# New DRAM scratch layouts and staging of queries, keys and position windows, with a regrouped score accumulation

A Trainium2 kernel in raw Bass, reviewed for correctness before it was run.

## The reference

~~~python
import numpy as np
import jax
import jax.numpy as jnp
def _softmax(x, axis=-1):
    return jax.nn.softmax(x, axis=axis)
def _gelu(x):
    return jax.nn.gelu(x, approximate=True)
def _silu(x):
    return jax.nn.silu(x)
def _sigmoid(x):
    return jax.nn.sigmoid(x)
def _layernorm(x, axis=-1, eps=1e-05):
    m = jnp.mean(x, axis=axis, keepdims=True)
    v = jnp.var(x, axis=axis, keepdims=True)
    return (x - m) / jnp.sqrt(v + eps)
def _scatter_add(tgt, idx, src, axis=0):
    return tgt.at[idx].add(src)
def _segment_sum(src, seg, n):
    return jax.ops.segment_sum(src, seg, n)
kernel_name = 'mk_macaron_d1_jaxref_r8_5af665'
def setup_inputs(seed: int=0):
    np.random.seed(seed)
    _w = jnp.asarray
    def _L0_attn_setup():
        import jax, jax.numpy as jnp
        import numpy as np
        EMBED_DIM = 128
        NUM_HEADS = 16
        HEAD_DIM = EMBED_DIM // NUM_HEADS
        def _sinusoid_pos_emb(seq_len, dim):
            pos = jnp.arange(seq_len, dtype=jnp.float32)
            idx = jnp.arange(dim // 2, dtype=jnp.float32)
            inv_freq = 1.0 / 10000.0 ** (2.0 * idx / dim)
            ang = pos[:, None] * inv_freq[None, :]
            return jnp.concatenate([jnp.sin(ang), jnp.cos(ang)], axis=-1)
        def _relative_shift(x):
            b, h, s, _ = x.shape
            x = jnp.pad(x, ((0, 0), (0, 0), (0, 0), (1, 0)))
            x = x.reshape(b, h, s + 1, s)
            return x[:, :, 1:, :].reshape(b, h, s, s)
        key = jax.random.key(seed)
        ks = jax.random.split(key, 12)
        D = EMBED_DIM
        sc = 1.0 / np.sqrt(D)
        inp = {'x': jax.random.normal(ks[0], (2, 256, D), dtype=jnp.float32)}
        for i, name in enumerate(['Wq', 'Wk', 'Wv', 'Wp', 'Wo']):
            inp[name] = jax.random.normal(ks[1 + i], (D, D), dtype=jnp.float32) * sc
            inp['b' + name[1].lower()] = jnp.zeros((D,), dtype=jnp.float32)
        inp['u'] = jax.random.normal(ks[6], (1, NUM_HEADS, 1, HEAD_DIM), dtype=jnp.float32) * 0.05
        inp['v'] = jax.random.normal(ks[7], (1, NUM_HEADS, 1, HEAD_DIM), dtype=jnp.float32) * 0.05
        return inp
    _L0_attn_in = _L0_attn_setup()
    def _L0_ffn_setup():
        import jax, jax.numpy as jnp
        import numpy as np
        LN_EPS = 1e-05
        def layer_norm(x, g, b):
            mu = jnp.mean(x, axis=-1, keepdims=True)
            var = jnp.mean(jnp.square(x - mu), axis=-1, keepdims=True)
            return (x - mu) * jax.lax.rsqrt(var + LN_EPS) * g + b
        def ternary_quant(w):
            scale = 1.0 / jnp.clip(jnp.mean(jnp.abs(w)), 1e-05)
            wq = jnp.clip(jnp.round(w * scale), -1.0, 1.0) / scale
            return w + jax.lax.stop_gradient(wq - w)
        key = jax.random.key(seed)
        ks = jax.random.split(key, 3)
        dim, hidden = (128, 512)
        B, S = (8, 128)
        x = jax.random.normal(ks[0], (B, S, dim), dtype=jnp.float32)
        w1 = jax.random.normal(ks[1], (hidden, dim), dtype=jnp.float32) * 0.02
        w2 = jax.random.normal(ks[2], (dim, hidden), dtype=jnp.float32) * 0.02
        return {'x': x, 'ln1_g': jnp.ones((dim,), jnp.float32), 'ln1_b': jnp.zeros((dim,), jnp.float32), 'w1': w1, 'b1': jnp.zeros((hidden,), jnp.float32), 'ln2_g': jnp.ones((hidden,), jnp.float32), 'ln2_b': jnp.zeros((hidden,), jnp.float32), 'w2': w2, 'b2': jnp.zeros((dim,), jnp.float32)}
    _L0_ffn_in = _L0_ffn_setup()
    _d = {'L0_attn_x': _L0_attn_in['x'], 'L0_attn_Wq': _L0_attn_in['Wq'], 'L0_attn_bq': _L0_attn_in['bq'], 'L0_attn_Wk': _L0_attn_in['Wk'], 'L0_attn_bk': _L0_attn_in['bk'], 'L0_attn_Wv': _L0_attn_in['Wv'], 'L0_attn_bv': _L0_attn_in['bv'], 'L0_attn_Wp': _L0_attn_in['Wp'], 'L0_attn_bp': _L0_attn_in['bp'], 'L0_attn_Wo': _L0_attn_in['Wo'], 'L0_attn_bo': _L0_attn_in['bo'], 'L0_attn_u': _L0_attn_in['u'], 'L0_attn_v': _L0_attn_in['v'], 'L0_ffn_ln1_g': _L0_ffn_in['ln1_g'], 'L0_ffn_ln1_b': _L0_ffn_in['ln1_b'], 'L0_ffn_w1': _L0_ffn_in['w1'], 'L0_ffn_b1': _L0_ffn_in['b1'], 'L0_ffn_ln2_g': _L0_ffn_in['ln2_g'], 'L0_ffn_ln2_b': _L0_ffn_in['ln2_b'], 'L0_ffn_w2': _L0_ffn_in['w2'], 'L0_ffn_b2': _L0_ffn_in['b2']}
    _x0 = _d['L0_attn_x']
    _d['L0_attn_x'] = jax.random.normal(jax.random.fold_in(jax.random.key(seed), 1), (4, 512, 128), dtype=_x0.dtype)
    del _x0
    return _d
def reference(L0_attn_x, L0_attn_Wq, L0_attn_bq, L0_attn_Wk, L0_attn_bk, L0_attn_Wv, L0_attn_bv, L0_attn_Wp, L0_attn_bp, L0_attn_Wo, L0_attn_bo, L0_attn_u, L0_attn_v, L0_ffn_ln1_g, L0_ffn_ln1_b, L0_ffn_w1, L0_ffn_b1, L0_ffn_ln2_g, L0_ffn_ln2_b, L0_ffn_w2, L0_ffn_b2):
    def _L0_attn_ref(x, Wq, bq, Wk, bk, Wv, bv, Wp, bp, Wo, bo, u, v):
        import jax, jax.numpy as jnp
        import numpy as np
        EMBED_DIM = 128
        NUM_HEADS = 16
        HEAD_DIM = EMBED_DIM // NUM_HEADS
        def _sinusoid_pos_emb(seq_len, dim):
            pos = jnp.arange(seq_len, dtype=jnp.float32)
            idx = jnp.arange(dim // 2, dtype=jnp.float32)
            inv_freq = 1.0 / 10000.0 ** (2.0 * idx / dim)
            ang = pos[:, None] * inv_freq[None, :]
            return jnp.concatenate([jnp.sin(ang), jnp.cos(ang)], axis=-1)
        def _relative_shift(x):
            b, h, s, _ = x.shape
            x = jnp.pad(x, ((0, 0), (0, 0), (0, 0), (1, 0)))
            x = x.reshape(b, h, s + 1, s)
            return x[:, :, 1:, :].reshape(b, h, s, s)
        B, S, D = x.shape
        H, P = (NUM_HEADS, HEAD_DIM)
        def heads(t):
            return t.reshape(B, S, H, P).transpose(0, 2, 1, 3)
        q = heads(x @ Wq + bq)
        k = heads(x @ Wk + bk)
        val = heads(x @ Wv + bv)
        pos = _sinusoid_pos_emb(S, D) @ Wp + bp
        pos = pos.reshape(S, H, P).transpose(1, 0, 2)
        content_score = jnp.einsum('bhsp,bhtp->bhst', q + u, k)
        pos_score = jnp.einsum('bhsp,htp->bhst', q + v, pos)
        pos_score = _relative_shift(pos_score)
        score = (content_score + pos_score) / jnp.sqrt(jnp.float32(P))
        weights = jax.nn.softmax(score, axis=-1)
        out = jnp.einsum('bhst,bhtp->bhsp', weights, val)
        out = out.transpose(0, 2, 1, 3).reshape(B, S, D)
        return out @ Wo + bo
    def _L0_ffn_ref(x, ln1_g, ln1_b, w1, b1, ln2_g, ln2_b, w2, b2):
        import jax, jax.numpy as jnp
        import numpy as np
        LN_EPS = 1e-05
        def layer_norm(x, g, b):
            mu = jnp.mean(x, axis=-1, keepdims=True)
            var = jnp.mean(jnp.square(x - mu), axis=-1, keepdims=True)
            return (x - mu) * jax.lax.rsqrt(var + LN_EPS) * g + b
        def ternary_quant(w):
            scale = 1.0 / jnp.clip(jnp.mean(jnp.abs(w)), 1e-05)
            wq = jnp.clip(jnp.round(w * scale), -1.0, 1.0) / scale
            return w + jax.lax.stop_gradient(wq - w)
        h = layer_norm(x, ln1_g, ln1_b)
        h = jnp.einsum('bsd,hd->bsh', h, ternary_quant(w1)) + b1
        h = jax.nn.gelu(h, approximate=False)
        h = layer_norm(h, ln2_g, ln2_b)
        out = jnp.einsum('bsh,dh->bsd', h, ternary_quant(w2)) + b2
        return out
    x = L0_attn_x
    x = x + 0.5 * _L0_ffn_ref(_layernorm(x, axis=-1), L0_ffn_ln1_g, L0_ffn_ln1_b, L0_ffn_w1, L0_ffn_b1, L0_ffn_ln2_g, L0_ffn_ln2_b, L0_ffn_w2, L0_ffn_b2)
    x = x + _L0_attn_ref(_layernorm(x, axis=-1), L0_attn_Wq, L0_attn_bq, L0_attn_Wk, L0_attn_bk, L0_attn_Wv, L0_attn_bv, L0_attn_Wp, L0_attn_bp, L0_attn_Wo, L0_attn_bo, L0_attn_u, L0_attn_v)
    x = x + 0.5 * _L0_ffn_ref(_layernorm(x, axis=-1), L0_ffn_ln1_g, L0_ffn_ln1_b, L0_ffn_w1, L0_ffn_b1, L0_ffn_ln2_g, L0_ffn_ln2_b, L0_ffn_w2, L0_ffn_b2)
    return x
_drawn_inputs = setup_inputs
def setup_inputs(seed=0):
    import zlib
    import numpy as np
    out = dict(_drawn_inputs(seed))
    spreads = {'L0_attn_bq': (0.0, 0.717),
     'L0_attn_bk': (0.0, 0.8),
     'L0_attn_bv': (0.0, 0.1),
     'L0_attn_bp': (0.0, 0.8),
     'L0_attn_bo': (0.0, 0.1),
     'L0_ffn_ln1_g': (1.0, 0.2),
     'L0_ffn_ln1_b': (0.0, 0.275),
     'L0_ffn_b1': (0.0, 0.1),
     'L0_ffn_ln2_g': (1.0, 0.2),
     'L0_ffn_ln2_b': (0.0, 0.284),
     'L0_ffn_b2': (0.0, 0.1)}
    factors = {'L0_attn_u': 8.0, 'L0_attn_v': 8.0}
    for name, (base, spread) in spreads.items():
        noise = np.random.default_rng([zlib.crc32(name.encode()), seed]).standard_normal(out[name].shape)
        drawn = base * np.exp(spread * noise) if base else spread * noise
        out[name] = jnp.asarray(drawn.astype(out[name].dtype))
    for name, factor in factors.items():
        out[name] = (out[name] * factor).astype(out[name].dtype)
    return out
~~~

## The kernel before

This version passed the check below.

Parts that the change does not touch are left out, as marked.

~~~python
from contextlib import ExitStack
import numpy as np
import concourse.bass as bass
from concourse import mybir
F32 = mybir.dt.float32
F16 = mybir.dt.float16
U32 = mybir.dt.uint32
ALU = mybir.AluOpType
ACT = mybir.ActivationFunctionType
AX = mybir.AxisListType
B, S, D = 4, 512, 128
H, HP = 16, 8
HID = 512
NT = B * S // 128
HC = HID // 128
NI = 8
NQ = S // 4 // NI
NG = S // NI
KB = S // 32
EPS = 1e-5
SCALE = float(HP) ** -0.5
NP = NQ // 2
ZW = 2 * S - NI
ZB0 = S - NI + 2
STEPS = (27, 22)
TURN_STEPS = ({1: 1, 4: 2, 8: 3}, {0: 1, 3: 2, 6: 3})
XHAT1_STEPS = {12: 0, 16: 1, 19: 2, 22: 3}
TURN1_STEPS = {14: 0, 18: 1, 20: 2, 23: 3}
QK_STEPS = {17: 0, 20: 1, 22: 2, 24: 3}
QK_BANKS = ((0, 1), (0, 1), (4, 5), (0, 1))
VW = S + S // NI
V_GROUPS = 4 * B
V_EARLY = 6
LOADS_FIRST = 6
LOADS = 16
def macaron_kernel(nc, ins, out):
    x_d, w12_d, vectors_d, rows_d, wqkv_d, wo_d, wp_emb_d, ident_d = ins
    qs_dram = nc.dram_tensor("qs_scratch", (D, 2, 3, B * S), F16, kind="Internal").ap()
    qc_dram = nc.dram_tensor("qc_scratch", (D, 4, B * S), F16, kind="Internal").ap()
    kc_dram = nc.dram_tensor("kc_scratch", (D, 4, B, S), F16, kind="Internal").ap()
    z_dram = nc.dram_tensor("z_scratch", (D, 2, 3, 2 * S), F16, kind="Internal").ap()
    at_dram = nc.dram_tensor("attn_scratch", (H, HP, 16, 128), F32, kind="Internal").ap()
    with ExitStack() as ctx:
        def sb(name, shape, dt=F32):
            return ctx.enter_context(nc.sbuf_tensor(name, shape, dt))
        def sem(name):
            return ctx.enter_context(nc.semaphore(name))
        x = sb("x", [128, NT, D])
        xT = sb("xT", [128, B * S])
        xh = sb("xh", [128, 4, D])
        ident = sb("ident", [128, 128])
        ones = sb("ones", [128, 128])
        w1T = sb("w1T", [128, HID], F16)
        w2c = sb("w2c", [128, HC, D + 1])
        mean16 = sb("mean16", [128, 1], F16)
        half_const = sb("half_const", [128, D])
        rows = sb("rows", [128, 2, D])
        wo_sb = sb("wo_sb", [128, D])
        vectors = sb("vectors", [128, 20])
        cols = sb("cols", [128, 32])
        minus_half = sb("minus_half", [128, 8])
        stat = sb("stat", [128, 4, 6])
        mv = sb("mv", [128, NT, 2])
        rs = sb("rs", [128, NT])
        gmean = sb("gmean", [128, NT])
        gvar = sb("gvar", [128, NT])
        grs = sb("grs", [128, NT])
        stage_q = sb("stage_q", [128, 2, 3, B * S], F16)
        stage_c = sb("stage_c", [128, 2, B * S], F16)
        stage_k = sb("stage_k", [128, 2, S], F16)
        stage_z = sb("stage_z", [128, 2, 3, ZW], F16)
        probs = sb("probs", [128, 6, S])
        negmax = sb("negmax", [128, 8])
        rowsum = sb("rowsum", [128, H * NQ])
        pT = sb("pT", [128, 2, NQ, S])
        v_rep = sb("v_rep", [128, B * KB, D])
        v_diag = sb("v_diag", [128, 2, B * KB, 4, HP])
        sqsum = sb("sqsum", [128, 512])
        o_sb = sb("o_sb", [128, 2, 128])
        pairs = [ctx.enter_context(nc.psum_tensor(f"pair{i}", [128, 2, 512], F32)) for i in range(4)]
        ps = [pairs[i // 2][:, i % 2, :] for i in range(8)]
        pTf = pT[:, :, :, :].rearrange("p a q s -> p (a q s)")
        wq_sb, wk_sb, wv_sb, wp_sb = (pTf[:, 128 * n:128 * n + 128] for n in range(4))
        embT = pTf[:, 512:1024]
        wq_s = pTf[:, 2048:2176]
        w2g = pTf[:, 2176:2688].rearrange("p (c n) -> p c n", c=HC)
        w2b = pTf[:, 2688:3200].rearrange("p (c n) -> p c n", c=HC)
        pf = pTf[:, 3584:4096]
        half = pTf[:, 4096:8192].bitcast(F16).rearrange("p (a n) -> p a n", a=4)
        uh, ul, kh, kl = (half[:, n, :] for n in range(4))
        vl = pTf[:, 8192:8192 + B * VW // 2].bitcast(F16).rearrange("p (b n) -> p b n", b=B)
        vh = pTf[:, 14336:14336 + B * VW // 2].bitcast(F16).rearrange("p (b n) -> p b n", b=B)
        k_full = pTf[:, 9344:9344 + S]
        zs = pTf[:, 10240:12288].bitcast(F16).rearrange("p (a n) -> p a n", a=4)
        w1_sb = pTf[:, 14336:14848].rearrange("p (c n) -> p c n", c=HC)
        w2_sb = pTf[:, 14848:15360]
        tern = pTf[:, 15360:16384].rearrange("p (a n) -> p a n", a=2)
        tmp_t = pTf[:, 4096:5120].rearrange("p (a n) -> p a n", a=2)
        vrf = v_rep[:, :, :].rearrange("p a n -> p (a n)")
        xT_high, xT_low = (vrf[:, n:n + 1024].bitcast(F16) for n in (0, 1024))
        ge = vrf[:, 2048:6144].rearrange("p (a n) -> p a n", a=8)
        sq = vrf[:, 6144:7680].rearrange("p (a n) -> p a n", a=3)
        sq_high, sq_low = (vrf[:, n:n + 256].bitcast(F16) for n in (7680, 7936))
# ... lines 104 to 193 left out
        out_done = sem("out_done")
        def x_made(eng, f, t):
            if f == 0:
                eng.wait_ge(x_in[t // 4], 16)
            elif f == 1:
                eng.wait_ge(ff[0]["x_new"], t + 1)
            else:
                eng.wait_ge(x_attn, t // 4 + 1)
        block = ctx.enter_context(nc.Block())
        def sums(m):
# ... lines 204 to 219 left out
            return h * NP + (n - 2) if n >= 3 else h * NP + ((6, 7, 5)[n] + 1 - NP)
        def v_tiles(n):
            return v_rep[:, 4 * n:4 * n + 4, :].rearrange("p a n -> p (a n)")
        SQ0 = 2 * (D + 1) + 2
        def ln_bank(f, g):
            return 6 + g % 2
        def by_row(n, dst, src):
            if n == 0:
                return (dst.rearrange("p (j i g) -> p j i g", j=4, i=NI),
                        src.rearrange("p (j g i) -> p j i g", j=4, i=NI))
            return dst.rearrange("p (i g) -> p i g", i=NI), src.rearrange("p (g i) -> p i g", i=NI)
        def stage_content(eng, h, par, b, done):
            c_rows = qc_dram.rearrange("(h p) t n -> h (p t) n", p=HP)[h]
            dst = stage_c[32 * b:32 * b + 32, par, :].rearrange("r (j b m) -> r j b m", j=4, b=B)[:, :, b]
            src = c_rows[:, b * S:(b + 1) * S].rearrange("r (j m) -> r j m", j=4)
            eng.dma_start(dst, src).then_inc(done, 16)
        def stage_keys(eng, h, par, done):
            k_rows = kc_dram.rearrange("(h p) t b n -> h b (p t) n", p=HP)[h]
            eng.dma_start(stage_k[:, par, :], k_rows).then_inc(done, 16)
        def stage_queries(eng, h, par, done, rows_i=range(NI)):
            q_rows = qs_dram.rearrange("(h p) t k n -> h (p t) k n", p=HP)[h]
            for ii in rows_i:
                i = NI - 1 - ii
                src = q_rows.rearrange("r k (b m) -> r (k b) m", b=B)[:, :, i * NG:(i + 1) * NG]
                dst = stage_q[16 * ii:16 * ii + 16, par, :, :].rearrange(
                    "r k (b m) -> r (k b) m", b=B)[:, :, i * NG:(i + 1) * NG]
                eng.dma_start(dst, src).then_inc(done, 16)
        def rep_ap(view, dims):
            return bass.AP(view.tensor, view.offset, [list(view.ap[0])] + [list(d) for d in dims])
        @block.sync
        def _(sp):
            xv = x_d.rearrange("b (t p) d -> b p t d", p=128)
            for b in range(B):
                sp.dma_start(x[:, 4 * b:4 * b + 4, :], xv[b]).then_inc(x_in[b], 16)
            sp.dma_start(pTf[:, 384:1024], wp_emb_d).then_inc(pos_weights_in, 16)
            sp.dma_start(pTf[:, 0:384], wqkv_d).then_inc(qkv_weights_in, 16)
            sp.dma_start(wo_sb[:, :], wo_d).then_inc(wo_in, 16)
            sp.wait_ge(pos_split, 2)
            for t, kind, src in ((0, 0, 0), (1, 0, 2), (0, 1, 0), (1, 1, 1), (0, 2, 2), (1, 2, 3)):
                sp.dma_start(z_dram[:, t, kind, :], zs[:, src, :]).then_inc(z_out, 16)
            def stage_pos(h, par):
                z_rows = z_dram.rearrange("(h p) t k n -> h (p t) k n", p=HP)[h]
                for kind, lo, hi in ((0, 0, ZW), (1, 0, S), (2, ZB0, ZW)):
                    zr = z_rows[:, kind, :]
                    src = bass.AP(zr.tensor, zr.offset + lo, [[1, NI]] + [list(zr.ap[0])] + [[1, hi - lo]])
                    sp.dma_start(stage_z[:, par, kind, lo:hi], src).then_inc(staged[par], 16)
            sp.wait_ge(z_out, 16 * 6)
            stage_pos(0, 0)
            stage_pos(1, 1)
            for b in range(B):
                c = slice(b * S, (b + 1) * S)
                sp.wait_ge(q_split, 2 * b + 1)
                sp.dma_start(qs_dram[:, :, 1, c], rep_ap(vh[:, b, :], [(0, 2), (1, S)])).then_inc(q_out, 16)
                sp.wait_ge(v_extended, 2 * b + 2)
                sp.dma_start(qs_dram[:, :, 0, c], rep_ap(vl[:, b, :], [(NG, 2), (1, S)])).then_inc(q_out, 16)
                sp.dma_start(qs_dram[:, :, 2, c], rep_ap(vh[:, b, NG:], [(0, 2), (1, S)])).then_inc(q_out, 16)
                sp.wait_ge(q_split, 2 * b + 2)
                for t, src in ((0, uh), (2, ul)):
                    sp.dma_start(qc_dram[:, t:t + 2, c], rep_ap(src[:, c], [(0, 2), (1, S)]))\
                        .then_inc(u_out[b], 16)
                if b < B - 1:
                    sp.wait_ge(k_split, b + 1)
                else:
                    sp.wait_ge(k_split_last, 1)
                for t in (0, 2):
                    sp.dma_start(kc_dram[:, t:t + 2, b, :], rep_ap(kh[:, c], [(B * S, 2), (1, S)]))\
                        .then_inc(k_out, 16)
            sp.wait_ge(q_out, 16 * 3 * B)
            sp.wait_ge(stage_zero, 8)
            stage_queries(sp, 0, 0, staged[0], range(NI - 2))
            sp.wait_ge(k_out, 32 * B)
            stage_keys(sp, 0, 0, staged[0])
            for b in range(B):
                sp.wait_ge(u_out[b], 32)
                stage_content(sp, 1, 1, b, staged[1])
            stage_keys(sp, 1, 1, staged[1])
            stage_queries(sp, 1, 1, staged[1])
            def stage(h, par):
                stage_pos(h, par)
                for b in range(B):
                    stage_content(sp, h, par, b, staged[par])
# ... lines 301 to 316 left out
            def read_o(h):
                sp.dma_start(attnT[HP * h:HP * h + HP, :], at_dram[h]).then_inc(attn_in, 16)
            for h in (H - 4, H - 3):
                send_o(h, h % 2)
# ... lines 321 to 331 left out
                sp.dma_start(ov[t], x[:, t, :]).then_inc(out_done, 16)
            sp.wait_ge(out_done, 16 * NT)
        @block.gpsimd
        def _(pool):
            nc.gpsimd.memset(ones[:, :], 1.0).then_inc(ones_set, 1)
            nc.gpsimd.memset(minus_half[:, :], -0.5).then_inc(ones_set, 1)
            nc.gpsimd.memset(mean16[:, :], 1.0 / HID).then_inc(ones_set, 1)
            nc.gpsimd.memset(w2c[:, :, D:D + 1], 1.0 / HID).then_inc(ones_set, 1)
            pool.wait_ge(ones_set, 4)
            nc.gpsimd.memset(zs[:, :, :].bitcast(U32), 0).then_inc(zs_zero, 1)
            for par in range(2):
                nc.gpsimd.memset(stage_c[:, par, :].bitcast(U32), 0).then_inc(stage_zero, 1)
            nc.gpsimd.memset(stage_q[:, 1, 2, :].bitcast(U32), 0).then_inc(stage_zero, 1)
            nc.gpsimd.memset(v_diag[:, 0, :, :, :], 0.0).then_inc(v_diag_zero, 1)
            def ln_rstd(f, g, groups=1):
                s = ln[f]
                tiles = slice(4 * g, 4 * (g + groups))
                var, r = mv[:, tiles, 1], rs[:, tiles]
                pool.wait_ge(s["mean"], tiles.stop)
                m, a = (1.0, EPS) if f == 1 else (1 + EPS, EPS * EPS)
                nc.gpsimd.tensor_scalar(r, var, m, a, ALU.mult, ALU.add).then_inc(s["rstd0_"], groups)
                pool.wait_ge(s["rstd0_"], g + groups)
                nc.gpsimd.tensor_tensor(r, r, minus_half[:, 0:4 * groups], ALU.pow).then_inc(s["rstd"], groups)
            def ln_low(f, g):
                s = ln[f]
                c = slice(g * 512, (g + 1) * 512)
                pool.wait_ge(s["xT"], 2 * g + 2)
                nc.gpsimd.tensor_tensor(xT_low[:, c], xT[:, c], xT_high[:, c], ALU.subtract)\
                    .then_inc(s["xT_low"], 1)
            def ffn(f):
                s = ff[f]
                for n in range(STEPS[f]):
# ... lines 364 to 368 left out
                    if n % 4 == 2 and g < B:
                        pool.wait_ge(ln[2 * f]["xhat"], 4 * g + 4)
                        if n == 2 and f == 0:
                            pool.wait_ge(const_ready, 1)
                        part = x[:, 4 * g:4 * g + 4, :]
                        nc.gpsimd.tensor_tensor(part, part, rep_ap(half_const[:, :], [(0, 4), (1, D)]), ALU.add)\
                            .then_inc(s["x_const"], 1)
                    g = (n - 8) // 4
                    if n % 4 == 0 and 0 <= g < B:
                        r, v = grs[:, 4 * g:4 * g + 4], gvar[:, 4 * g:4 * g + 4]
                        pool.wait_ge(s["gvar"], g + 1)
                        nc.gpsimd.tensor_scalar(r, v, 0.0, EPS, ALU.max, ALU.add).then_inc(s["gvar_eps"], 1)
                        pool.wait_ge(s["gvar_eps"], g + 1)
                        nc.gpsimd.tensor_tensor(r, r, minus_half[:, 0:4], ALU.pow).then_inc(s["grstd"], 1)
                    if f == 1:
                        continue
                    if n % 4 == 1 and 0 <= (n - 9) // 4 < B:
                        ln_rstd(1, (n - 9) // 4)
                    if n - 1 in QK_STEPS:
                        b = QK_STEPS[n - 1]
                        pool.wait_ge(q_split, 2 * b + 1)
                        nc.gpsimd.tensor_copy(vl[:, b, S:VW], vl[:, b, 1:NG + 1]).then_inc(v_extended, 1)
                        nc.gpsimd.tensor_copy(vh[:, b, S:VW], vh[:, b, 1:NG + 1]).then_inc(v_extended, 1)
                        if b < B - 1:
                            c = slice(b * S, (b + 1) * S)
                            pool.wait_ge(k_high, 2 * b + 2)
                            nc.gpsimd.tensor_tensor(kl[:, c], k_full, kh[:, c], ALU.subtract).then_inc(k_split, 1)
                    if n in (22, 24, 26):
                        b = (22, 24, 26).index(n)
                        pool.wait_ge(u_out[b], 32)
                        stage_content(pool, 0, 0, b, staged_first)
            ln_rstd(0, 0)
            ln_low(0, 0)
            ln_rstd(0, 1)
            ffn(0)
            pool.wait_ge(q_out, 16 * 3 * B)
            pool.wait_ge(stage_zero, 8)
            stage_queries(pool, 0, 0, staged_first, range(NI - 2, NI))
            pool.wait_ge(u_out[B - 1], 32)
            stage_content(pool, 0, 0, B - 1, staged_first)
            def spread_v(h, par):
                for quad in range(4):
                    q = slice(32 * quad, 32 * quad + 32)
                    pool.wait_ge(v_diag_ready, h * 4 + quad)
                    nc.gpsimd.tensor_copy(v_diag[q, par, :, quad, :],
                                          v_rep[q, :, bass.ds(h * HP, HP)]).then_inc(v_diag_ready, 1)
            nc.gpsimd.memset(v_diag[:, 1, :, :, :], 0.0).then_inc(v_diag_zero, 1)
            pool.wait_ge(v_diag_zero, 2)
            for par in range(2):
                pool.wait_ge(v_copied[par], V_GROUPS // 2)
            spread_v(0, 0)
            spread_v(1, 1)
            pool.wait_ge(v_diag_ready, 8)
            pool.wait_ge(bo_ready, 1)
            for g in range(B):
                part = x[:, 4 * g:4 * g + 4, :]
                nc.gpsimd.tensor_tensor(part, part, rep_ap(bo_row, [(0, 4), (1, D)]), ALU.add)\
                    .then_inc(x_bo, 1)
            pool.wait_ge(x_bo, B)
            with pool.Fori(0, (H - 2) // 2) as it:
                for k in range(2):
                    pool.wait_ge(av_ready, it * 2 + (k + 1))
                    spread_v(it * 2 + (2 + k), k)
            pool.wait_ge(v_diag_ready, 4 * H)
            for b in (1, 3):
                c = slice(b * S, (b + 1) * S)
                pool.wait_ge(attn_in, 16 * H)
                pool.wait_ge(rec_out, 4 * (b // 2 + 1))
                nc.gpsimd.tensor_tensor(attnT[:, c], attnT[:, c], rec_tokens[:, b // 2, :], ALU.mult)\
                    .then_inc(attn_scaled_odd, 1)
# ... lines 439 to 446 left out
        def _(act):
# ... lines 448 to 450 left out
            act.dma_start(rows[:, :, :].rearrange("p a n -> p (a n)"),
                          bass.AP(rows_d.tensor, rows_d.offset, [[0, 128], [1, 2 * D]])).then_inc(rows_in, 16)
            def ln_evac(f, g):
                s = ln[f]
# ... lines 455 to 457 left out
                if f == 1:
                    nc.scalar.activation(xT[:, c], src, ACT.Copy).then_inc(s["xT"], 1)
                else:
                    nc.scalar.activation(xT_high[:, c], src, ACT.Identity, scale=g1c, bias=lb1c)\
# ... lines 462 to 464 left out
            def q_high_halves(b):
# ... lines 466 to 468 left out
                for n, (hi, bias) in enumerate(((vh[:, b, 0:S], qvc), (uh[:, b * S:(b + 1) * S], quc))):
                    dst, src = by_row(1 - n, hi, ps[QK_BANKS[b][0]])
                    nc.scalar.activation(dst, src, ACT.Identity, bias=bias).then_inc(q_high, 1)
            def k_high_half(b):
                act.wait_ge(k_mm, b + 1)
                nc.scalar.activation(kh[:, b * S:(b + 1) * S], ps[QK_BANKS[b][1]], ACT.Identity, bias=bkc).then_inc(k_high, 1)
                if b < B - 1:
                    if b:
# ... lines 477 to 519 left out
            def exp_tile(h, q):
# ... lines 521 to 524 left out
                nc.scalar.activation(probs[:, q % 6, :], score_pair(q // 2)[:, q % 2, :], ACT.Exp,
                                     bias=negmax[:, q % 8:q % 8 + 1],
                                     accum_out=rowsum[:, bass.ds(h * NQ + q, 1)]).then_inc(probs_ready, 1)
            def take_o(h, par, pair):
                act.wait_ge(av_ready, h + 1)
# ... lines 530 to 559 left out
        def _(dve):
            steps = [0]
            def chain(ins):
                ins.then_inc(dve_step, 1)
                steps[0] += 1
                dve.wait_ge(dve_step, steps[0])
# ... lines 566 to 580 left out
                nc.vector.tensor_scalar(xh[:, t % 4, :], x[:, t, :], mv[:, t, 0:1], rs[:, t:t + 1],
                                        ALU.subtract, ALU.mult).then_inc(s["xhat"], 1)
            def ln_xhats(f, g):
                for t in range(4 * g, 4 * g + 4):
                    ln_xhat(f, t)
            def ternary(n, w):
                sc = wscale[:, n:n + 1]
                nc.vector.tensor_scalar(tmp_t[:, 0, :], w, sc, 0.5, ALU.mult, ALU.is_gt)
                chain(nc.vector.tensor_scalar(tmp_t[:, 1, :], w, sc, -0.5, ALU.mult, ALU.is_lt))
                nc.vector.tensor_tensor(tern[:, n, :], tmp_t[:, 0, :], tmp_t[:, 1, :], ALU.subtract)\
                    .then_inc(tern_ready, 1)
                dve.wait_ge(tern_ready, n + 1)
            for par, n in ((0, 0), (0, 1), (0, 2), (1, 0), (1, 1)):
                nc.vector.memset(stage_q[:, par, n, :].bitcast(U32), 0).then_inc(stage_zero, 1)
            ln_stats(0, 0)
            dve.wait_ge(w_in, 16)
            nc.vector.tensor_reduce(wsum[:, 0:1], w1_sb, AX.XY, ALU.add,
                                    apply_absolute_value=True)
            nc.vector.tensor_reduce(wsum[:, 1:2], w2_sb, AX.X, ALU.add,
                                    apply_absolute_value=True).then_inc(wsum_ready, 1)
            ln_xhats(0, 0)
            dve.wait_ge(wtotal_ready, 1)
            chain(nc.vector.tensor_scalar(wclip, ps[2][:, 0:2], 1.0 / (D * HID), 1e-5, ALU.mult, ALU.max))
            chain(nc.vector.reciprocal(wscale, wclip))
            nc.vector.reciprocal(wstep, wscale).then_inc(step_ready, 1)
            ternary(0, w1_sb.rearrange("p c n -> p (c n)"))
# ... lines 607 to 617 left out
            for dst, v, done in ((w2g, g2c, w2g_ready), (w2b, lb2c, w2b_ready)):
                nc.vector.scalar_tensor_tensor(dst, ps[3].rearrange("p (c n) -> p c n", c=HC), half_step,
                                               rep_ap(v, [(1, HC), (0, D)]), ALU.mult, ALU.mult)\
                    .then_inc(done, 1)
            ln_stats(0, 2)
            def centre_w2():
# ... lines 624 to 631 left out
            def split_positions():
                dve.wait_ge(pos_f, 1)
                dve.wait_ge(zs_zero, 1)
                chain(nc.vector.tensor_copy(zs[:, 0, 0:S], pf))
                nc.vector.tensor_copy(zs[:, 2, S + 1:2 * S], zs[:, 0, 0:S - 1]).then_inc(pos_split, 1)
                chain(nc.vector.tensor_tensor(zs[:, 1, 0:S], pf, zs[:, 0, 0:S], ALU.subtract))
                nc.vector.tensor_copy(zs[:, 3, S + 1:2 * S], zs[:, 1, 0:S - 1]).then_inc(pos_split, 1)
            def query_biases():
                for dst, src in ((quc, uc), (qvc, vc)):
                    chain(nc.vector.tensor_tensor(dst, bqc, src, ALU.add))
                    nc.vector.tensor_scalar(dst, dst, SCALE, None, ALU.mult).then_inc(bias_cols_ready, 1)
                dve.wait_ge(qkv_weights_in, 16)
                nc.vector.tensor_scalar(wq_s, wq_sb, SCALE, None, ALU.mult).then_inc(wq_scaled, 1)
# ... lines 645 to 713 left out
            def q_low_halves(b):
                c = slice(b * S, (b + 1) * S)
                dve.wait_ge(q_high, 2 * b + 2)
                for n, (hi, lo, bias) in enumerate(((vh[:, b, 0:S], vl[:, b, 0:S], qvc), (uh[:, c], ul[:, c], quc))):
                    dst, src = by_row(1 - n, lo, ps[QK_BANKS[b][0]])
                    high = by_row(1 - n, hi, ps[QK_BANKS[b][0]])[0]
                    for j in range(4 if n else 1):
                        part = (slice(None), j) if n else (slice(None),)
                        ins = nc.vector.scalar_tensor_tensor(dst[part], src[part], bias, high[part],
                                                             ALU.add, ALU.subtract)
                    ins.then_inc(q_split, 1)
            def k_low_half(b):
                c = slice(b * S, (b + 1) * S)
                dve.wait_ge(k_high, 2 * b + 1)
                nc.vector.scalar_tensor_tensor(kl[:, c], ps[QK_BANKS[b][1]], bkc, kh[:, c], ALU.add, ALU.subtract)\
                    .then_inc(k_split_last, 1)
            centre_w2()
            ffn(0)
            dve.wait_ge(bv_mm, 1)
            dve.wait_ge(rows_in, 16)
            nc.vector.tensor_tensor(bo_row, bo_row, ps[6][:, 0:D], ALU.add).then_inc(bo_ready, 1)
            for b in range(B):
                dve.wait_ge(u_out[b], 32)
            dve.wait_ge(k_out, 32 * B)
            dve.wait_ge(q_out, 16 * 3 * B)
            def row_max(h, n):
                dve.wait_ge(scores_ready, h * NP + (n + 1))
                nc.vector.tensor_reduce(negmax[:, 2 * n % 8:2 * n % 8 + 2], score_pair(n)[:, :, :], AX.X,
                                        ALU.max, negate=True).then_inc(max_ready, 1)
            def turn(h, par, n):
                dve.wait_ge(probs_ready, h * NQ + (2 * n + 2))
                if n == 0 and not (isinstance(h, int) and h < 2):
                    dve.wait_ge(av_ready, h - 1)
                nc.vector.transpose(pT[:, par, 2 * n:2 * n + 2, :].rearrange("p a s -> p (a s)"),
                                    probs[:, 2 * n % 6:2 * n % 6 + 2, :].rearrange("p a s -> p (a s)"))\
                    .then_inc(pT_ready, 1)
            def head(h, par, first=False):
                for n in range(NP):
                    row_max(h, n)
# ... lines 753 to 768 left out
            for e in range(HP):
                ins = nc.vector.tensor_copy(recx[:, :, :, e], src)
            ins.then_inc(recx_ready, 1)
            dve.wait_ge(attn_in, 16 * H)
            av = attnT.rearrange("p (b j q i) -> p b q j i", b=B, j=4, q=NQ)
            def scale_attention(b):
                for n in range(4):
# ... lines 776 to 778 left out
                    ins = nc.vector.tensor_tensor(a, a, r, ALU.mult)
                ins.then_inc(attn_scaled, 1)
            dve.wait_ge(rec_out, 8)
            scale_attention(0)
# ... lines 783 to 791 left out
        def _(pe):
            mm = nc.tensor.matmul
            pe.wait_ge(ones_set, 1)
            pe.wait_ge(wsum_ready, 1)
            mm(ps[2][:, 0:2], ones[:, :], wsum, start=True, stop=True).then_inc(wtotal_ready, 1)
            def turn_weights(n, bank):
                pe.wait_ge(tern_ready, n + 1)
                for c in range(HC):
                    ins = nc.tensor.transpose(bank[:, c * 128:(c + 1) * 128],
                                              tern[:, n, c * 128:(c + 1) * 128], ident[:, :])
                ins.then_inc(tern_turned, 1)
            def ln_turn(f, t):
                s = ln[f]
# ... lines 805 to 812 left out
            def mean_squares(s, g):
                pe.wait_ge(s["sq_split"], 2 * g + 2)
                for t in range(4):
# ... lines 816 to 818 left out
                    ins = mm(o, sq_low[:, k], mean16[:, :], start=False, stop=True)
                ins.then_inc(s["sq_mean"], 1)
            def ffn(f):
                s = ff[f]
                for n in range(STEPS[f]):
                    g, c = divmod(n, HC)
                    if n < NT:
# ... lines 826 to 830 left out
                        mm(ps[n % 2], w1T[:, k], xT_high[:, tokens], start=True, stop=False)
                        mm(ps[n % 2], w1T[:, k], xT_low[:, tokens], start=False, stop=True).then_inc(s["hid"], 1)
                    if n % 4 == 3 and 7 <= n < 4 * B + 3:
                        mean_squares(s, (n - 7) // 4)
                    t = n - 5
                    if 0 <= t < NT:
# ... lines 837 to 850 left out
                        for c in range(HC):
                            ins = mm(out_tile(t), ge[:, (4 * g + c) % 8, k], w2c[:, c, :],
                                     start=(c == 0), stop=(c == HC - 1))
                        ins.then_inc(s["ffn"], 1)
                    if n == 4 * B + 4:
                        mean_squares(s, B - 1)
# ... lines 857 to 863 left out
                    if n == 3:
                        pe.wait_ge(pos_weights_in, 16)
                        pe.wait_ge(pivot_ready, 1)
                        mm(ps[5], wp_sb, embT, start=True, stop=True).then_inc(pos_mm, 1)
                    if n == 2:
                        for bank, src, ready, done in ((4, w2g, w2g_ready, w2_summed),
                                                       (2, w2b, w2b_ready, const_summed)):
                            pe.wait_ge(ready, 1)
                            for c in range(HC):
                                ins = mm(ps[bank][:, 0:D], ones[:, :], src[:, c, :], start=(c == 0),
                                         stop=(c == HC - 1))
                            ins.then_inc(done, 1)
                    if n in TURN1_STEPS:
                        for t in range(4):
# ... lines 878 to 883 left out
            def q_product(b):
# ... lines 885 to 891 left out
                else:
                    pe.wait_ge(q_split, 2 * ((b + 1) // 2))
                mm(ps[QK_BANKS[b][0]], wq_s, xT[:, b * S:(b + 1) * S], start=True, stop=True).then_inc(q_mm, 1)
            def k_product(b):
                if b % 2:
                    pe.wait_ge(k_split, (b + 1) // 2)
                mm(ps[QK_BANKS[b][1]], wk_sb, xT[:, b * S:(b + 1) * S], start=True, stop=True).then_inc(k_mm, 1)
            def v_product(m):
                b, t = divmod(m, 4)
# ... lines 901 to 904 left out
                if m in (V_EARLY + 2, V_EARLY + 3):
                    pe.wait_ge(q_split, 2 * 3)
                    pe.wait_ge(k_split, 3)
                elif m >= V_EARLY + 4:
# ... lines 909 to 911 left out
                for kq in range(4):
                    tokens = xT[:, b * S + 128 * t + 32 * kq:b * S + 128 * t + 32 * kq + 32]
                    for j in range(4):
                        ins = mm(ps[v_bank(m)][32 * j:32 * j + 32, kq * D:(kq + 1) * D], tokens, wv_sb,
                                 start=True, stop=True, skip_group_check=True)
                ins.then_inc(v_mm, 1)
            pe.wait_ge(ident_in, 16)
            for t in range(4):
                ln_turn(0, t)
            turn_weights(0, ps[0])
            pe.wait_ge(gelu_b1_ready, 1)
            mm(ps[5][:, 0:HC], ones[:, :], gelu_b1, start=True, stop=True).then_inc(pivot_summed, 1)
            pe.wait_ge(w1_ready, 1)
            ffn(0)
            pe.wait_ge(wo_in, 16)
            pe.wait_ge(vectors_in, 16)
            mm(ps[6][:, 0:D], rep_ap(bvc, [(0, D)]), wo_sb[:, :], start=True, stop=True).then_inc(bv_mm, 1)
            for par in range(2):
                pe.wait_ge(v_copied[par], V_GROUPS // 2)
            pe.wait_ge(bo_ready, 1)
            def scores(h, par, q):
                if not (isinstance(h, int) and h * NQ + q < 6):
                    pe.wait_ge(probs_ready, slot_before(h, q // 2) * 2 + (q % 2 - 1))
                bank = score_pair(q // 2)[:, q % 2, :]
                def rows(a, j):
                    return a.rearrange("k (b g) -> k b g", g=NG)[:, :, j * NQ + q]
                all_rows = stage_c[:, par, :].rearrange("k (m g) -> k m g", g=NQ)[:, :, q]
                for j in range(4):
                    mm(bank[32 * j:32 * j + 32, :], all_rows[:, 32 * j:32 * j + 32], stage_k[:, par, :],
                       start=True, stop=False, skip_group_check=True)
                for j in range(4):
                    a0 = 128 * j + NI * q
                    o = bank[32 * j:32 * j + 32, :]
                    m0 = S - NI - a0
                    mm(o, rows(stage_q[:, par, 0, :], j), stage_z[:, par, 0, m0:m0 + S], start=False,
                       stop=False, skip_group_check=True)
                for j in range(4):
                    a0 = 128 * j + NI * q
                    n = a0 + NI
                    m0 = S - NI - a0
                    mm(bank[32 * j:32 * j + 32, 0:n], rows(stage_q[:, par, 1, :], j),
                       stage_z[:, par, 1, m0:m0 + n], start=False, stop=False, skip_group_check=True)
                for j in range(4):
                    a0 = 128 * j + NI * q
                    m0 = S - NI - a0
                    ins = mm(bank[32 * j:32 * j + 32, a0 + 2:S], rows(stage_q[:, par, 2, :], j),
                             stage_z[:, par, 2, m0 + a0 + 2:m0 + S], start=False, stop=True,
                             skip_group_check=True)
                if q % 2:
                    ins.then_inc(scores_ready, 1)
            def values(h, par, kb, q0=0, q1=NQ):
                if kb == 0:
                    pe.wait_ge(pT_ready, h * NP + q1 // 2)
                    pe.wait_ge(v_diag_ready, (h + 1) * 4)
                    if not (isinstance(h, int) and h < 2):
                        pe.wait_ge(o_ready, h - 1)
                for b in range(B):
                    mov = pT[:, par, q0:q1, 32 * kb + NI * b:32 * kb + NI * (b + 1)]
                    ins = mm(ps[4 + par][32 * b:32 * b + 32, NI * q0:NI * q1],
                             v_diag[:, par, b * KB + kb, :, :].rearrange("p j e -> p (j e)"), mov,
                             start=(kb == 0), stop=(kb == KB - 1), skip_group_check=True)
                if kb == KB - 1 and q1 == NQ:
                    ins.then_inc(av_ready, 1)
            LAG = 6
            def head(h, par, staged_count, first=False):
                pe.wait_ge(staged[par], staged_count)
                for q in range(NQ):
                    scores(h, par, q)
# ... lines 980 to 997 left out
            for n in range(4):
                for q in range(4 * n, 4 * n + 4):
                    ins = mm(ps[n][:, (q % 4) * 128:(q % 4 + 1) * 128],
                             recx[:, q, :, :].rearrange("p h e -> p (h e)"), ident[:, :], start=True, stop=True)
                ins.then_inc(rec_turned, 1)
            pe.wait_ge(o_ready, H)
            pe.wait_ge(wo_in, 16)
            for b in range(B):
# ... lines 1006 to 1008 left out
                for t in range(4):
                    ins = mm(ps[4 + b % 2][:, t * 128:(t + 1) * 128],
                             attnT[:, b * S + t * 128:b * S + (t + 1) * 128], wo_sb[:, :],
                             start=True, stop=True)
                ins.then_inc(wo_mm, 1)
                if b == 2:
                    for t in range(4):
# ... lines 1016 to 1019 left out
def kernel(**inputs):
# ... lines 1021 to 1044 left out
    for name, value in laid_out:
        value = np.ascontiguousarray(value)
        arrays[f"in_{name}"] = value
        args.append(nc.dram_tensor(f"in_{name}", value.shape, mybir.dt.from_np(value.dtype),
                                   kind="ExternalInput").ap())
    out = nc.dram_tensor("out_0", (B, S, D), F32, kind="ExternalOutput").ap()
# ... lines 1051 to 1054 left out
~~~

## The change

The change stores queries, content queries, keys and position tables in DRAM in the order in which each head loads them. Key and content loads then become plain row-contiguous transfers, and query loads move longer runs. The low and high fp16 query halves take the two rows per feature, while the position halves become two passes, each with a lower window and an upper window packed side by side in `stage_z`. This shrinks `stage_q`, `stage_z` and the query scratch and cuts the number of query and position write DMAs, at about the same matmul work.

~~~diff
--- before.py
+++ after.py
@@ -31,15 +31,16 @@
 VW = S + S // NI
 V_GROUPS = 4 * B
 V_EARLY = 6
 LOADS_FIRST = 6
-LOADS = 16
+LOADS = 17
+ZR = ZW - ZB0
 def macaron_kernel(nc, ins, out):
     x_d, w12_d, vectors_d, rows_d, wqkv_d, wo_d, wp_emb_d, ident_d = ins
-    qs_dram = nc.dram_tensor("qs_scratch", (D, 2, 3, B * S), F16, kind="Internal").ap()
-    qc_dram = nc.dram_tensor("qc_scratch", (D, 4, B * S), F16, kind="Internal").ap()
-    kc_dram = nc.dram_tensor("kc_scratch", (D, 4, B, S), F16, kind="Internal").ap()
-    z_dram = nc.dram_tensor("z_scratch", (D, 2, 3, 2 * S), F16, kind="Internal").ap()
+    qs_dram = nc.dram_tensor("qs_scratch", (D, 2, B, VW), F16, kind="Internal").ap()
+    qc_dram = nc.dram_tensor("qc_scratch", (H, B, 2, HP, 2, S), F16, kind="Internal").ap()
+    kc_dram = nc.dram_tensor("kc_scratch", (H, B, 2, HP, 2, S), F16, kind="Internal").ap()
+    z_dram = nc.dram_tensor("z_scratch", (D, 2, 4, 2 * S), F16, kind="Internal").ap()
     at_dram = nc.dram_tensor("attn_scratch", (H, HP, 16, 128), F32, kind="Internal").ap()
     with ExitStack() as ctx:
         def sb(name, shape, dt=F32):
             return ctx.enter_context(nc.sbuf_tensor(name, shape, dt))
@@ -64,12 +65,12 @@
         rs = sb("rs", [128, NT])
         gmean = sb("gmean", [128, NT])
         gvar = sb("gvar", [128, NT])
         grs = sb("grs", [128, NT])
-        stage_q = sb("stage_q", [128, 2, 3, B * S], F16)
+        stage_q = sb("stage_q", [128, 2, B * NI, 2, NG], F16)
         stage_c = sb("stage_c", [128, 2, B * S], F16)
         stage_k = sb("stage_k", [128, 2, S], F16)
-        stage_z = sb("stage_z", [128, 2, 3, ZW], F16)
+        stage_z = sb("stage_z", [128, 2, 2, S + ZR], F16)
         probs = sb("probs", [128, 6, S])
         negmax = sb("negmax", [128, 8])
         rowsum = sb("rowsum", [128, H * NQ])
         pT = sb("pT", [128, 2, NQ, S])
@@ -87,8 +88,9 @@
         w2b = pTf[:, 2688:3200].rearrange("p (c n) -> p c n", c=HC)
         pf = pTf[:, 3584:4096]
         half = pTf[:, 4096:8192].bitcast(F16).rearrange("p (a n) -> p a n", a=4)
         uh, ul, kh, kl = (half[:, n, :] for n in range(4))
+        VQ = 2 * (14336 - 8192)
         vl = pTf[:, 8192:8192 + B * VW // 2].bitcast(F16).rearrange("p (b n) -> p b n", b=B)
         vh = pTf[:, 14336:14336 + B * VW // 2].bitcast(F16).rearrange("p (b n) -> p b n", b=B)
         k_full = pTf[:, 9344:9344 + S]
         zs = pTf[:, 10240:12288].bitcast(F16).rearrange("p (a n) -> p a n", a=4)
@@ -228,23 +230,31 @@
                 return (dst.rearrange("p (j i g) -> p j i g", j=4, i=NI),
                         src.rearrange("p (j g i) -> p j i g", j=4, i=NI))
             return dst.rearrange("p (i g) -> p i g", i=NI), src.rearrange("p (g i) -> p i g", i=NI)
         def stage_content(eng, h, par, b, done):
-            c_rows = qc_dram.rearrange("(h p) t n -> h (p t) n", p=HP)[h]
+            rows32 = qc_dram.rearrange("h b a p d n -> h b (a p d) n")[h][b]
             dst = stage_c[32 * b:32 * b + 32, par, :].rearrange("r (j b m) -> r j b m", j=4, b=B)[:, :, b]
-            src = c_rows[:, b * S:(b + 1) * S].rearrange("r (j m) -> r j m", j=4)
-            eng.dma_start(dst, src).then_inc(done, 16)
+            eng.dma_start(dst, rows32.rearrange("r (j m) -> r j m", j=4)).then_inc(done, 16)
         def stage_keys(eng, h, par, done):
-            k_rows = kc_dram.rearrange("(h p) t b n -> h b (p t) n", p=HP)[h]
-            eng.dma_start(stage_k[:, par, :], k_rows).then_inc(done, 16)
+            eng.dma_start(stage_k[:, par, :], kc_dram.rearrange("h b a p d n -> h (b a p d) n")[h]).then_inc(done, 16)
         def stage_queries(eng, h, par, done, rows_i=range(NI)):
-            q_rows = qs_dram.rearrange("(h p) t k n -> h (p t) k n", p=HP)[h]
+            q_rows = qs_dram.rearrange("(h p) t b n -> h (p t) b n", p=HP)[h]
             for ii in rows_i:
                 i = NI - 1 - ii
-                src = q_rows.rearrange("r k (b m) -> r (k b) m", b=B)[:, :, i * NG:(i + 1) * NG]
-                dst = stage_q[16 * ii:16 * ii + 16, par, :, :].rearrange(
-                    "r k (b m) -> r (k b) m", b=B)[:, :, i * NG:(i + 1) * NG]
-                eng.dma_start(dst, src).then_inc(done, 16)
+                dst = stage_q[16 * ii:16 * ii + 16, par, :, :, :].rearrange("r (b i) k g -> r b i (k g)", b=B)[:, :, i]
+                eng.dma_start(dst, q_rows[:, :, i * NG:(i + 2) * NG]).then_inc(done, 16)
+        def write_queries(eng, b, r, done):
+            eng.dma_start(qs_dram[r, :, b, :], rep_ap(vl[r, b, :], [(VQ, 2), (1, VW)])).then_inc(done, 16)
+        def write_content(eng, b, h0, h1, done):
+            c = slice(b * S, (b + 1) * S)
+            for a in range(2):
+                eng.dma_start(qc_dram[h0:h1, b, a].rearrange("h p d n -> h (p d n)"), half[HP * h0:HP * h1, 0:2, c])\
+                    .then_inc(done, 16)
+        def write_keys(eng, b):
+            c = slice(b * S, (b + 1) * S)
+            for a in range(2):
+                eng.dma_start(kc_dram[:, b, a].rearrange("h p d n -> h (p d n)"),
+                              rep_ap(half[:, 2 + a, c], [(0, 2), (1, S)])).then_inc(k_out, 16)
         def rep_ap(view, dims):
             return bass.AP(view.tensor, view.offset, [list(view.ap[0])] + [list(d) for d in dims])
         @block.sync
         def _(sp):
@@ -254,39 +264,32 @@
             sp.dma_start(pTf[:, 384:1024], wp_emb_d).then_inc(pos_weights_in, 16)
             sp.dma_start(pTf[:, 0:384], wqkv_d).then_inc(qkv_weights_in, 16)
             sp.dma_start(wo_sb[:, :], wo_d).then_inc(wo_in, 16)
             sp.wait_ge(pos_split, 2)
-            for t, kind, src in ((0, 0, 0), (1, 0, 2), (0, 1, 0), (1, 1, 1), (0, 2, 2), (1, 2, 3)):
-                sp.dma_start(z_dram[:, t, kind, :], zs[:, src, :]).then_inc(z_out, 16)
+            for t in range(2):
+                sp.dma_start(z_dram[:, t, :, :], zs).then_inc(z_out, 16)
             def stage_pos(h, par):
                 z_rows = z_dram.rearrange("(h p) t k n -> h (p t) k n", p=HP)[h]
-                for kind, lo, hi in ((0, 0, ZW), (1, 0, S), (2, ZB0, ZW)):
-                    zr = z_rows[:, kind, :]
-                    src = bass.AP(zr.tensor, zr.offset + lo, [[1, NI]] + [list(zr.ap[0])] + [[1, hi - lo]])
-                    sp.dma_start(stage_z[:, par, kind, lo:hi], src).then_inc(staged[par], 16)
-            sp.wait_ge(z_out, 16 * 6)
+                for low in range(2):
+                    for kind, lo, at, n in ((low, 0, 0, S), (2 + low, ZB0, S, ZR)):
+                        zr = z_rows[:, kind, :]
+                        src = bass.AP(zr.tensor, zr.offset + lo, [[1, NI]] + [list(zr.ap[0])] + [[1, n]])
+                        sp.dma_start(stage_z[:, par, low, at:at + n], src).then_inc(staged[par], 16)
+            sp.wait_ge(z_out, 16 * 2)
             stage_pos(0, 0)
             stage_pos(1, 1)
             for b in range(B):
-                c = slice(b * S, (b + 1) * S)
-                sp.wait_ge(q_split, 2 * b + 1)
-                sp.dma_start(qs_dram[:, :, 1, c], rep_ap(vh[:, b, :], [(0, 2), (1, S)])).then_inc(q_out, 16)
                 sp.wait_ge(v_extended, 2 * b + 2)
-                sp.dma_start(qs_dram[:, :, 0, c], rep_ap(vl[:, b, :], [(NG, 2), (1, S)])).then_inc(q_out, 16)
-                sp.dma_start(qs_dram[:, :, 2, c], rep_ap(vh[:, b, NG:], [(0, 2), (1, S)])).then_inc(q_out, 16)
+                write_queries(sp, b, slice(0, D), q_out)
                 sp.wait_ge(q_split, 2 * b + 2)
-                for t, src in ((0, uh), (2, ul)):
-                    sp.dma_start(qc_dram[:, t:t + 2, c], rep_ap(src[:, c], [(0, 2), (1, S)]))\
-                        .then_inc(u_out[b], 16)
+                write_content(sp, b, 0, H, u_out[b])
                 if b < B - 1:
                     sp.wait_ge(k_split, b + 1)
                 else:
                     sp.wait_ge(k_split_last, 1)
-                for t in (0, 2):
-                    sp.dma_start(kc_dram[:, t:t + 2, b, :], rep_ap(kh[:, c], [(B * S, 2), (1, S)]))\
-                        .then_inc(k_out, 16)
-            sp.wait_ge(q_out, 16 * 3 * B)
-            sp.wait_ge(stage_zero, 8)
+                write_keys(sp, b)
+            sp.wait_ge(q_out, 16 * B)
+            sp.wait_ge(stage_zero, 6)
             stage_queries(sp, 0, 0, staged[0], range(NI - 2))
             sp.wait_ge(k_out, 32 * B)
             stage_keys(sp, 0, 0, staged[0])
             for b in range(B):
@@ -340,9 +343,8 @@
             pool.wait_ge(ones_set, 4)
             nc.gpsimd.memset(zs[:, :, :].bitcast(U32), 0).then_inc(zs_zero, 1)
             for par in range(2):
                 nc.gpsimd.memset(stage_c[:, par, :].bitcast(U32), 0).then_inc(stage_zero, 1)
-            nc.gpsimd.memset(stage_q[:, 1, 2, :].bitcast(U32), 0).then_inc(stage_zero, 1)
             nc.gpsimd.memset(v_diag[:, 0, :, :, :], 0.0).then_inc(v_diag_zero, 1)
             def ln_rstd(f, g, groups=1):
                 s = ln[f]
                 tiles = slice(4 * g, 4 * (g + groups))
@@ -400,10 +402,10 @@
             ln_rstd(0, 0)
             ln_low(0, 0)
             ln_rstd(0, 1)
             ffn(0)
-            pool.wait_ge(q_out, 16 * 3 * B)
-            pool.wait_ge(stage_zero, 8)
+            pool.wait_ge(q_out, 16 * B)
+            pool.wait_ge(stage_zero, 6)
             stage_queries(pool, 0, 0, staged_first, range(NI - 2, NI))
             pool.wait_ge(u_out[B - 1], 32)
             stage_content(pool, 0, 0, B - 1, staged_first)
             def spread_v(h, par):
@@ -589,10 +591,12 @@
                 chain(nc.vector.tensor_scalar(tmp_t[:, 1, :], w, sc, -0.5, ALU.mult, ALU.is_lt))
                 nc.vector.tensor_tensor(tern[:, n, :], tmp_t[:, 0, :], tmp_t[:, 1, :], ALU.subtract)\
                     .then_inc(tern_ready, 1)
                 dve.wait_ge(tern_ready, n + 1)
-            for par, n in ((0, 0), (0, 1), (0, 2), (1, 0), (1, 1)):
-                nc.vector.memset(stage_q[:, par, n, :].bitcast(U32), 0).then_inc(stage_zero, 1)
+            for par in range(2):
+                for b in (0, 2):
+                    nc.vector.memset(stage_q[:, par, b * NI:(b + 2) * NI, :, :].bitcast(U32), 0)\
+                        .then_inc(stage_zero, 1)
             ln_stats(0, 0)
             dve.wait_ge(w_in, 16)
             nc.vector.tensor_reduce(wsum[:, 0:1], w1_sb, AX.XY, ALU.add,
                                     apply_absolute_value=True)
@@ -734,9 +738,9 @@
             nc.vector.tensor_tensor(bo_row, bo_row, ps[6][:, 0:D], ALU.add).then_inc(bo_ready, 1)
             for b in range(B):
                 dve.wait_ge(u_out[b], 32)
             dve.wait_ge(k_out, 32 * B)
-            dve.wait_ge(q_out, 16 * 3 * B)
+            dve.wait_ge(q_out, 16 * B)
             def row_max(h, n):
                 dve.wait_ge(scores_ready, h * NP + (n + 1))
                 nc.vector.tensor_reduce(negmax[:, 2 * n % 8:2 * n % 8 + 2], score_pair(n)[:, :, :], AX.X,
                                         ALU.max, negate=True).then_inc(max_ready, 1)
@@ -932,32 +936,24 @@
             def scores(h, par, q):
                 if not (isinstance(h, int) and h * NQ + q < 6):
                     pe.wait_ge(probs_ready, slot_before(h, q // 2) * 2 + (q % 2 - 1))
                 bank = score_pair(q // 2)[:, q % 2, :]
-                def rows(a, j):
-                    return a.rearrange("k (b g) -> k b g", g=NG)[:, :, j * NQ + q]
                 all_rows = stage_c[:, par, :].rearrange("k (m g) -> k m g", g=NQ)[:, :, q]
                 for j in range(4):
                     mm(bank[32 * j:32 * j + 32, :], all_rows[:, 32 * j:32 * j + 32], stage_k[:, par, :],
                        start=True, stop=False, skip_group_check=True)
-                for j in range(4):
-                    a0 = 128 * j + NI * q
-                    o = bank[32 * j:32 * j + 32, :]
-                    m0 = S - NI - a0
-                    mm(o, rows(stage_q[:, par, 0, :], j), stage_z[:, par, 0, m0:m0 + S], start=False,
-                       stop=False, skip_group_check=True)
-                for j in range(4):
-                    a0 = 128 * j + NI * q
-                    n = a0 + NI
-                    m0 = S - NI - a0
-                    mm(bank[32 * j:32 * j + 32, 0:n], rows(stage_q[:, par, 1, :], j),
-                       stage_z[:, par, 1, m0:m0 + n], start=False, stop=False, skip_group_check=True)
-                for j in range(4):
-                    a0 = 128 * j + NI * q
-                    m0 = S - NI - a0
-                    ins = mm(bank[32 * j:32 * j + 32, a0 + 2:S], rows(stage_q[:, par, 2, :], j),
-                             stage_z[:, par, 2, m0 + a0 + 2:m0 + S], start=False, stop=True,
-                             skip_group_check=True)
+                for low in range(2):
+                    for j in range(4):
+                        a0 = 128 * j + NI * q
+                        n = a0 + NI
+                        m0 = S - NI - a0
+                        mm(bank[32 * j:32 * j + 32, 0:n], stage_q[:, par, :, 0, j * NQ + q],
+                           stage_z[:, par, low, m0:m0 + n], start=False, stop=False, skip_group_check=True)
+                    for j in range(4):
+                        a0 = 128 * j + NI * q
+                        n = S - a0 - 2
+                        ins = mm(bank[32 * j:32 * j + 32, a0 + 2:S], stage_q[:, par, :, 1, j * NQ + q],
+                                 stage_z[:, par, low, S:S + n], start=False, stop=low == 1, skip_group_check=True)
                 if q % 2:
                     ins.then_inc(scores_ready, 1)
             def values(h, par, kb, q0=0, q1=NQ):
                 if kb == 0:
~~~

## The check

The check is the build for the chip, then a run in the instruction-level simulator with its race detector on. The run must end, and the outputs must be finite and agree with the reference within bounds. The ways it can end:

A. it passes
B. a data race: two accesses to the same memory (SBUF, PSUM or DRAM) that nothing orders, a PSUM bank conflict among them
C. a semaphore race: a wait that different increments can meet, or an increment or clear that is not ordered with a wait and can change what the wait sees
D. deadlock or hang: instructions wait on each other for ever, whether the build finds the cycle, the simulator stops, or the run times out
E. NaN or inf turns up in an output or on the way
F. wrong values: finite, but they differ from the reference by more than the check allows
G. a read of memory that was never written or still holds another tile's data, or an access out of bounds
H. the build refuses the kernel: no space, an operand or instruction that the hardware rules do not allow, or a check of the builder such as low-precision accumulation
I. the chip stops the program with an error

## The review, before the run

**Load counts.** `stage_pos` now issues 2 × 2 = 4 DMAs. Content adds 4, keys 1 and queries 8, which gives 17 = `LOADS`. For head 0, `staged_first` gets 4 content and 2 query loads, still 6. `staged[0]` gets 4 + 6 + 1 = 11 = 17 − 6. Head 1 gets all 17 on `staged[1]`. Waits in the omitted lines should follow if they are written with `LOADS`.

**Other counts.**
- `z_out`: 2 DMAs against `16 * 2`.
- `q_out`: one DMA per batch, 64, against `16 * B` on sp, pool and dve.
- `u_out[b]`: two DMAs against 32. `k_out`: two per batch against `32 * B`.
- `stage_zero`: 2 pool memsets of `stage_c` and 4 vector memsets against 6. The removed pool memset and the 5 old vector memsets account for the old 8.

**Write ordering.** `write_queries` waits only on `v_extended, 2 * b + 2`. The pool issues both tail copies after `q_split, 2 * b + 1`. The vector engine raises that after `q_high, 2 * b + 2`, so the scalar engine's `vh` and the vector engine's `vl` are both ordered transitively. `write_content` waits on `q_split, 2 * b + 2`, and `write_keys` on `k_split` or `k_split_last`, as before. The vector engine still waits on `u_out`, `k_out` and `q_out` before `turn` overwrites `pT`.

**Deadlock.** The pool extends batches 0 to 3 at n = 18, 21, 23 and 25. It waits on `u_out[0..2]` at n = 22, 24 and 26. Each needed `v_extended` and earlier `k_split` precedes its wait, so there is no cycle.

**`VQ`.** 2 × (14336 − 8192) = 12288 fp16 elements takes `vl` to `vh`. The furthest element, 28672 + 2304 − 1 = 30975, stays inside the 32768-element row. The wide middle step passes over `k_full` and `zs` without touching them. The old `kh`/`kl` DMA spanned other batches' `kh` in the same way and was accepted.

**Query layout.** `stage_q` takes `qs[.., i*NG:(i+2)*NG]`, so k = 0 is row i and k = 1 is row i + 1. For i = 7 the slice ends at 576 = `VW`. Weight column b·8 + i matches the content order. The four vector memsets cover 0:16 and 16:32 for both parities, so the block zeros are complete.

**Position windows.** The lower index is (7 − i) + 504 − a0 + t = 511 − s + t. This is `pos[S-1-s+t]` up to t = s, then zeros. m0 + n is always 512, so the read stays in the first S columns. The upper index is 506 + (7 − i) + (t − a0 − 2) = 511 − s + t, and the shifted table holds `pos[t-s-2]` there. Its length 510 − a0 is at most `ZR`. The largest source index is 506 + 7 + 509 = 1022 < 1024. The meaningless tail element at s = 511 multiplies only zeros.

**Products.** Rows t = 0 and 1 hold `vl` and `vh`, and `z_dram` repeats `zs` for both, so the passes give (vl + vh)·ph and (vl + vh)·pl. For content, both sides use (a p d): a selects kh or kl, d selects uh or ul. All four products appear once.

**PSUM.** The content matmul with `start=True` writes all 512 columns of each quadrant first, and later matmuls only accumulate. `scores_ready` still rides on the last matmul of an odd q. Columns below a0 + 2 had no final `stop` before either.

**Build.** SBUF use falls. All merged dimensions are mergeable, and the weight stride of 128 elements is legal. The place that deserves the least trust is `write_content`/`write_keys`: the DRAM side is [16, 8192] and the SBUF side is [128, 2, 512]. Flattened order and element count agree (131072). Both slow dimensions are divisible by 16. The version before already paired differently split sides, such as [128, 512] with [4, 32, 512] and [8, 2048] with [8, 16, 128]. A builder that forces one common shape would need four dimensions here, which is the remaining doubt. A count fixed in an omitted line is the next.

Chances: A 78%, B 4%, C 2%, D 4%, E 1%, F 3%, G 1%, H 6%, I 1%.

Forecast: A

## The result

The version passed the check. It also gave the right result on a Trainium2 chip.

## Which parts matter

Each of these was run through the same check:

- the change without its part at lines 258 to 279 (from `for t, kind, src in ((0, 0, 0), (1, 0, 2), (0, 1, 0), (1, 1, 1), (0, 2`) of the kernel before: was refused by the build ("IndexError: index 2 for dimension 2 is out of range [0, 2) for [128, 2, 2, 1022]. Note bass does not support negative indexing. /   line 1052, in kernel: macaron_kernel(nc, args, out) /   line 259, in macaron_kernel: @block.sync")
- the change without its part at lines 738 to 959 (from `dve.wait_ge(q_out, 16 * 3 * B)`) of the kernel before: was refused by the build ("ValueError: Input dims and shape must have the same length. input_dims = [["k"], ["b", "g"]], input_shape = [128, 2, 64] /   line 990, in _: head(0, 0, 16 * (LOADS - LOADS_FIRST), True) /   line 983, in head: scores(h, par, q)")

## Why

The check settles that this version builds, ends, shows no race and agrees with the reference. The two partial runs were both refused by the build. They show that the staging code and the score code must change with the tile shapes, and they say nothing of values or ordering. The slips named below were not run.

**Load counts.** `LOADS` becomes 17 because `stage_pos` now issues four DMAs where it issued three. The second refusal quotes the wait of head 0: `head(0, 0, 16 * (LOADS - LOADS_FIRST), True)`, which is 176. The loads on `staged[0]` are 4 position, 6 query and 1 key, so 11 × 16 = 176. The other six loads of head 0 (four content, two query) go to `staged_first`. With `LOADS` left at 16, the wait would be 160 and at least one load could still be in flight when the score matmuls begin.

**Lowered waits.** `z_out` gets two DMAs against `16 * 2`. `q_out` gets one per batch against `16 * B`. `stage_zero` gets two pool and four vector memsets against 6. An old value left in any of these waits could never be reached, and its engine would wait for ever.

**The dropped wait on `q_split`.** `write_queries` follows `sp.wait_ge(v_extended, 2 * b + 2)` alone. The pool makes both tail copies only after `pool.wait_ge(q_split, 2 * b + 1)`. The vector engine raises that count after writing `vl`, which follows `dve.wait_ge(q_high, 2 * b + 2)` and so the scalar engine's `vh`. One wait therefore covers both halves and both tails.

**Query rows.** `q_rows[:, :, i * NG:(i + 2) * NG]` brings row i and row i + 1 as one run of 128 elements. For i = 7 it ends at 576 = `VW`, so the tail holds row 0 of the next group (the last group has none, and its tail element meets only zeros). `VQ` = 12288 fp16 elements is the distance from `vl` to `vh`. The last element read is 30975, within the partition's 32768.

**Position windows.** Write s = a0 + i, with block ii = 7 − i.
- The lower matmul reads table index 504 − a0 + ii + t = 511 − s + t. That is the reference's `pos[511-s+t]` for t ≤ s and zero beyond.
- The upper matmul reads 506 + ii + (t − a0 − 2), again 511 − s + t, from the copy shifted to start at 513. It gives `pos[t-s-2]` for t ≥ s + 2 and zero below.

So the columns that both matmuls cover are counted once, and t = s + 1 stays zero. The packed width is 512 + 510 = 1022, the number in the first refusal. The table's largest index used is 1022 of 1024. A wrong `ZB0` or packing offset would have shifted the upper scores.

**Products.** `z_dram` holds `zs` for both t, while the query rows hold `vl` and `vh`. The two passes over `low` therefore give all four high and low products. For content, `write_content` puts uh and ul in d, and `write_keys` puts kh and kl in a. Both loads flatten as (a p d), so partitions pair correctly. Swapping a and d on one side only would give uh·kh and ul·kl twice and the cross products never.

**PSUM.** The content matmul with `start=True` covers all 512 columns of each quadrant before any accumulation. `scores_ready` still follows the last matmul of an odd q.

**Not settled.** The omitted lines hold the waits that guard reuse of the staging buffers in later heads. The pass covers them as they ran, but their text cannot be traced here. How much accuracy the extra low-by-low product adds was not run.

## On a chip

This version also gave the right result on a Trainium2 chip, so what stays open is what that result does not cover, such as other timings, other inputs and other prior state. The accumulation rests on each `start=True` matmul clearing the written-bits (not the data) of its own bank and quadrants, which the Trainium skill's PSUM page reports as measured on trn2.

## The review in hindsight

The forecast was right. Two steps decided it: recounting every semaphore whose number of DMAs changed ("11 = 17 − 6" for head 0), and reducing both position windows to the same index, 511 − s + t, checked against the zeros of the shifted table.

The dropped `q_split` wait could have opened a race. It was closed by following the chain from the scalar engine through the vector engine and the pool to `v_extended`.

The least trusted place, the differently split sides of the DMAs in `write_content` and `write_keys`, turned out to build. The review already had evidence that pointed this way, since the earlier version paired [128, 512] with [4, 32, 512]. Its remaining caution about the builder was reasonable, because no code shown states the builder's rule. The other caution, a count in an omitted line, is answered for head 0's wait on `staged[0]` by the line quoted in the second refusal. No real flaw stands out.

## What to carry to other kernels

When a change alters how many DMAs feed a semaphore, recount every wait on it with numbers, including waits on other engines and constants such as `LOADS`. When a scratch layout is reordered, write out the flattened row order on both sides of each matmul, and the table index as a function of row and column with its extremes. When a wait disappears, look for another wait that carries the same order through a third engine. A part left out that the build refuses over shapes, as here, shows that the shapes belong together and nothing of values or ordering.
